# A change to a kernel

A Trainium2 kernel in raw Bass. Each change is traced through the code before it is run; then its result is given, and at the end why.

## The reference

~~~python
import numpy as np
import jax
import jax.numpy as jnp
def _softmax(x, axis=-1):
    return jax.nn.softmax(x, axis=axis)
def _gelu(x):
    return jax.nn.gelu(x, approximate=True)
def _silu(x):
    return jax.nn.silu(x)
def _sigmoid(x):
    return jax.nn.sigmoid(x)
def _layernorm(x, axis=-1, eps=1e-05):
    m = jnp.mean(x, axis=axis, keepdims=True)
    v = jnp.var(x, axis=axis, keepdims=True)
    return (x - m) / jnp.sqrt(v + eps)
def _scatter_add(tgt, idx, src, axis=0):
    return tgt.at[idx].add(src)
def _segment_sum(src, seg, n):
    return jax.ops.segment_sum(src, seg, n)
kernel_name = 'mk_rec_standalone_d1_rec_r8_b4fa67'
def setup_inputs(seed: int=0):
    np.random.seed(seed)
    _w = jnp.asarray
    def _rec_inputs():
        import jax
        import jax.numpy as jnp
        _rk = jax.random.key(seed)
        r_x = -9.29491e-05 + 1.00016 * jax.random.normal(jax.random.fold_in(_rk, 1), (2048, 39, 64), jnp.float32)
        return r_x
    r_x = _rec_inputs()
    def _L0_rec_setup():
        import jax, jax.numpy as jnp
        import numpy as np
        key = jax.random.key(seed)
        ks = jax.random.split(key, 4)
        B, F, D, A = (256, 39, 64, 64)
        x = jax.random.normal(ks[0], (B, F, D), dtype=jnp.float32)
        W_w = jax.random.normal(ks[1], (D, A), dtype=jnp.float32) * (1.0 / np.sqrt(D))
        b_w = jnp.zeros((A,), dtype=jnp.float32)
        W_h = jax.random.normal(ks[2], (A,), dtype=jnp.float32) * (1.0 / np.sqrt(A))
        b_h = jnp.zeros((1,), dtype=jnp.float32)
        W_p = jax.random.normal(ks[3], (D, 1), dtype=jnp.float32) * (1.0 / np.sqrt(D))
        b_p = jnp.zeros((1,), dtype=jnp.float32)
        return {'x': x, 'W_w': W_w, 'b_w': b_w, 'W_h': W_h, 'b_h': b_h, 'W_p': W_p, 'b_p': b_p}
    _L0_rec_all = _L0_rec_setup()
    _L0_rec_in = {k: v for k, v in _L0_rec_all.items() if k in ('W_w', 'b_w', 'W_h', 'b_h', 'W_p', 'b_p')}
    del _L0_rec_all
    return {'r_x': r_x, 'L0_rec_W_w': _L0_rec_in['W_w'], 'L0_rec_b_w': _L0_rec_in['b_w'], 'L0_rec_W_h': _L0_rec_in['W_h'], 'L0_rec_b_h': _L0_rec_in['b_h'], 'L0_rec_W_p': _L0_rec_in['W_p'], 'L0_rec_b_p': _L0_rec_in['b_p']}
def reference(r_x, L0_rec_W_w, L0_rec_b_w, L0_rec_W_h, L0_rec_b_h, L0_rec_W_p, L0_rec_b_p):
    import jax
    import jax.numpy as jnp
    def _L0_rec_ref(x, W_w, b_w, W_h, b_h, W_p, b_p):
        import jax, jax.numpy as jnp
        import numpy as np
        B, F, D = x.shape
        row, col = np.triu_indices(F, k=1)
        ip = x[:, row, :] * x[:, col, :]
        hidden = jax.nn.relu(jnp.einsum('bpd,da->bpa', ip, W_w) + b_w)
        logits = jnp.einsum('bpa,a->bp', hidden, W_h) + b_h[0]
        a = jax.nn.softmax(logits, axis=1)[:, :, None]
        pooled = jnp.sum(a * ip, axis=1)
        return pooled @ W_p + b_p
    y = _L0_rec_ref(r_x, L0_rec_W_w, L0_rec_b_w, L0_rec_W_h, L0_rec_b_h, L0_rec_W_p, L0_rec_b_p)
    return y
_drawn_inputs = setup_inputs
def setup_inputs(seed=0):
    import zlib
    import numpy as np
    out = dict(_drawn_inputs(seed))
    spreads = {'L0_rec_b_w': (0.0, 0.1)}
    factors = {}
    for name, (base, spread) in spreads.items():
        noise = np.random.default_rng([zlib.crc32(name.encode()), seed]).standard_normal(out[name].shape)
        drawn = base * np.exp(spread * noise) if base else spread * noise
        out[name] = jnp.asarray(drawn.astype(out[name].dtype))
    for name, factor in factors.items():
        out[name] = (out[name] * factor).astype(out[name].dtype)
    return out
~~~

## The kernel

This version passes the check below.

~~~python
import concourse.bass as bass
from concourse import mybir
from contextlib import ExitStack
def bass_pairwise_attention_pooling(
    nc: bass.Bass,
    x: bass.AP,
    w_hidden: bass.AP,
    b_hidden: bass.AP,
    w_logit: bass.AP,
    b_logit: bass.AP,
    w_out: bass.AP,
    b_out: bass.AP,
    y: bass.AP,
):
    fp32 = mybir.dt.float32
    ALU = mybir.AluOpType
    ACT = mybir.ActivationFunctionType
    AX = mybir.AxisListType
    BATCHES, FIELDS, D = x.shape
    A = w_hidden.shape[1]
    P = 2 * D
    assert P == 128 and A == D and FIELDS % 2 == 1
    HALF = BATCHES // 2
    OFFSETS = FIELDS // 2
    PAIRS = FIELDS * OFFSETS
    WIDE = FIELDS + OFFSETS
    QUADS = 4
    STEPS = HALF // QUADS
    GROUP_STEPS = P // 2 // QUADS
    GROUPS = STEPS // GROUP_STEPS
    BLOCK_STEPS = 4
    BLOCKS = STEPS // BLOCK_STEPS
    GROUP_BLOCKS = GROUP_STEPS // BLOCK_STEPS
    ROW_DUOS = BLOCK_STEPS * QUADS // 2
    BLOCK_DUOS = 2 * ROW_DUOS
    ROWS = D + FIELDS
    TILE = 32
    LINE = 2 * TILE
    assert D == 2 * TILE and FIELDS >= TILE and WIDE <= LINE
    FIRST_FIELD = FIELDS - TILE
    PIECES = ((FIRST_FIELD, TILE), (0, FIRST_FIELD))
    assert GROUP_BLOCKS == 4
    BANK = 512
    HCOLS = (PAIRS + 1) // 2
    THIRDS = 3
    CHUNKS = THIRDS * BLOCK_STEPS
    ITEMS = CHUNKS + 1
    CROSS_AT = 2
    CHUNK = 2 * PAIRS // THIRDS
    XCOLS = ROW_DUOS * FIELDS
    LOWEST = -3.0e38
    assert XCOLS <= BANK and CHUNK <= BANK and CHUNK * THIRDS == 2 * PAIRS
    SLOTS = (1, 0, 1, 0, 2, 0, 1, 2, 0, 1, 0, 2)
    GRAM_SLOT = 2
    HELD = 7
    def place(item):
        return CROSS_AT if item == "gram" else item + (item >= CROSS_AT)
    def slot_of(item):
        return GRAM_SLOT if item == "gram" else SLOTS[item]
    def reads_before(item, v):
        others = [place(other) for other in (*range(CHUNKS), "gram") if slot_of(other) == slot_of(item)]
        same = [at for at in others if at < place(item)]
        if same:
            return ITEMS * v + max(same) + 1
        if isinstance(v, int) and v == 0:
            return None
        return ITEMS * (v - 1) + max(others) + 1
    FIRST_X = ((0, slice(0, ROW_DUOS), 2), (0, slice(ROW_DUOS, 2 * ROW_DUOS), 0), (1, slice(0, 2 * ROW_DUOS), 2))
    first_x_dram = x.rearrange("(v u b) f d -> u f v b d", v=BLOCKS, u=2)
    x_rows_dram = x.rearrange("(v p h) f (e d) -> h e f v p d", v=BLOCKS, h=2, e=2)
    gram = nc.dram_tensor("gram", [BATCHES, FIELDS, WIDE], fp32, kind="Internal").ap()
    gram_blocks = gram.rearrange("(v u p h) i w -> h u i v p w", h=2, v=BLOCKS, u=2)
    gram_rows = gram.rearrange("(t q h) i w -> h q t (i w)", h=2, q=QUADS)
    y_rows_dram = y.rearrange("(g c) o -> g (c o)", g=GROUPS)
    ctx = ExitStack()
    with ctx:
        def sb(name, shape, dt=fp32):
            return ctx.enter_context(nc.sbuf_tensor(name, shape, dt))
        def ps(name, shape):
            return ctx.enter_context(nc.psum_tensor(name, shape, fp32))
        def sem(name):
            return ctx.enter_context(nc.semaphore(name))
        w_tiles = sb("w_tiles", [P, P])
        b_col = sb("b_col", [P, 1])
        wp_col = sb("wp_col", [P, 1])
        bh_col = sb("bh_col", [P, 1])
        bp_col = sb("bp_col", [P, 1])
        head_cols = sb("head_cols", [P, 2, TILE + GROUP_STEPS - 1])
        head_w = sb("head_w", [P, BLOCK_STEPS, 2, TILE])
        ident = sb("ident", [P, P])
        first_x_rows = sb("first_x_rows", [ROWS, 2 * ROW_DUOS, D])
        x_rows = sb("x_rows", [P, BLOCK_DUOS, 2, TILE])
        x_wide = sb("x_wide", [P, BLOCK_DUOS, LINE])
        x_scaled = sb("x_scaled", [P, BLOCK_DUOS, FIELDS])
        prod = sb("prod", [P, BLOCK_STEPS, QUADS * PAIRS])
        hidden = sb("hidden", [P, BLOCK_STEPS, 2, 2 * PAIRS])
        gram_out = sb("gram_out", [P, 2, 2, ROW_DUOS, WIDE])
        values = sb("values", [P, 2 * HCOLS])
        neg_max = sb("neg_max", [P, 1])
        exp_bias = sb("exp_bias", [P, 1])
        logits_copy = sb("logits_copy", [P, 2, HCOLS])
        exps = sb("exps", [P, 2, HCOLS])
        weighted = sb("weighted", [P, 2 * HCOLS])
        exp_sum = sb("exp_sum", [P, 1])
        pooled = sb("pooled", [P, 1])
        inv_sum = sb("inv_sum", [P, 1])
        y_all = sb("y_all", [P, GROUPS])
        y_rows = sb("y_rows", [GROUPS, P])
        z = ps("z", [P, 3, 2, BANK])
        logits = ps("logits", [P, 2, BANK])
        zeroed = sem("zeroed")
        x_rows_zeroed = sem("x_rows_zeroed")
        z_cleared = sem("z_cleared")
        w_loaded = sem("w_loaded")
        head_cols_loaded = sem("head_cols_loaded")
        b_col_loaded = sem("b_col_loaded")
        wp_col_loaded = sem("wp_col_loaded")
        scalars_loaded = sem("scalars_loaded")
        head_w_ready = sem("head_w_ready")
        ident_ready = sem("ident_ready")
        first_x_loaded = [sem(f"first_x_loaded{i}") for i in range(3)]
        x_loaded = sem("x_loaded")
        x_cols_ready = sem("x_cols_ready")
        x_turned = sem("x_turned")
        x_spread = sem("x_spread")
        act_spread = sem("act_spread")
        x_scaled_ready = sem("x_scaled_ready")
        gram_wrapped = sem("gram_wrapped")
        gram_written = [sem(f"gram_written{i}") for i in range(2)]
        values_loaded = sem("values_loaded")
        first_prod_ready = sem("first_prod_ready")
        prod_ready = sem("prod_ready")
        z_claimed = sem("z_claimed")
        z_ready = sem("z_ready")
        z_read = sem("z_read")
        half_done = sem("half_done")
        logits_done = sem("logits_done")
        logits_opened = sem("logits_opened")
        max_ready = sem("max_ready")
        bias_ready = sem("bias_ready")
        logits_free = sem("logits_free")
        exps_ready = sem("exps_ready")
        pooled_ready = sem("pooled_ready")
        inv_ready = sem("inv_ready")
        y_ready = sem("y_ready")
        y_turned = sem("y_turned")
        y_rows_ready = sem("y_rows_ready")
        y_stored = sem("y_stored")
        N_SCALARS = 2
        GRAM_DMAS = 4
        VALUE_DMAS = 2 * QUADS
        block = ctx.enter_context(nc.Block())
        @block.sync
        def _(sp):
            def load(v):
                if isinstance(v, int) and v == 1:
                    sp.wait_ge(x_rows_zeroed, 1)
                else:
                    sp.wait_ge(x_spread, v + 1)
                for h in range(2):
                    for e in range(2):
                        for j, (first, rows) in enumerate(PIECES):
                            at = h * D + e * TILE
                            sp.dma_start(x_rows[at:at + rows, :, j, :],
                                         x_rows_dram[h, e, first:first + rows, bass.ds(v, 1), :, :]
                                         ).then_inc(x_loaded, 16)
            def write_gram(v, slot):
                sp.wait_ge(gram_wrapped, v + 1)
                for u in range(2):
                    for h in range(2):
                        at = (h ^ u) * D
                        sp.dma_start(gram_blocks[h, u, :, bass.ds(v, 1), :, :],
                                     gram_out[at:at + FIELDS, slot, u, :, :]).then_inc(gram_written[slot], 16)
            def load_values(g):
                if not (isinstance(g, int) and g == 0):
                    sp.wait_ge(pooled_ready, g)
                for written in gram_written:
                    sp.wait_ge(written, 16 * GRAM_DMAS * (GROUP_BLOCKS // 2) * (g + 1))
                for q in range(QUADS):
                    for h in range(2):
                        at = 32 * q + GROUP_STEPS * h
                        first = gram_rows[h, q, bass.ds(GROUP_STEPS * g, GROUP_STEPS), 1:2]
                        bands = bass.AP(first.tensor, first.offset,
                                        [first.ap[0], [WIDE + 1, FIELDS], [1, OFFSETS]])
                        sp.dma_start(values[at:at + GROUP_STEPS, 0:PAIRS].rearrange(
                            "p (i k) -> p i k", k=OFFSETS), bands).then_inc(values_loaded, 16)
            for i, (u, batches, _) in enumerate(FIRST_X):
                sp.dma_start(first_x_rows[u * D:u * D + FIELDS, batches, :],
                             first_x_dram[u, :, 0, batches, :]).then_inc(first_x_loaded[i], 16)
            for h in range(2):
                sp.dma_start(b_col[h * D:(h + 1) * D, :],
                             b_hidden.rearrange("(a o) -> a o", o=1)).then_inc(b_col_loaded, 16)
            for h in range(2):
                sp.dma_start(wp_col[h * D:(h + 1) * D, :], w_out).then_inc(wp_col_loaded, 16)
            sp.wait_ge(zeroed, 1)
            for h in range(2):
                for b in range(2):
                    at = GROUP_STEPS - 1 + GROUP_STEPS * (h ^ b)
                    sp.dma_start(head_cols[h * D:(h + 1) * D, b, at:at + 1],
                                 w_logit.rearrange("(a o) -> a o", o=1)).then_inc(head_cols_loaded, 16)
            for col, scalar in ((bh_col, b_logit), (bp_col, b_out)):
                sp.dma_start(col[:, :],
                             scalar.rearrange("(a o) -> a o", o=1).broadcast_to((P, 1))).then_inc(scalars_loaded, 16)
            load(1)
            def group(g, last=False):
                for m in range(GROUP_BLOCKS):
                    v = GROUP_BLOCKS * g + m
                    write_gram(v, m % 2)
                    if not (last and m >= GROUP_BLOCKS - 2):
                        load(v + 2)
                load_values(g)
            group(0)
            with sp.Fori(1, GROUPS - 1) as g:
                group(g)
            group(GROUPS - 1, last=True)
            sp.wait_ge(y_rows_ready, 1)
            sp.dma_start(y_rows_dram, y_rows[:, :]).then_inc(y_stored, 16)
            sp.wait_ge(y_stored, 16)
        @block.gpsimd
        def _(pool):
            nc.gpsimd.memset(ident[:, :], 0.0).then_inc(ident_ready, 1)
            pool.wait_ge(ident_ready, 1)
            nc.gpsimd.affine_select(out=ident[:, :], in_=ident[:, :], compare_op=ALU.not_equal, fill=1.0, base=0,
                                    pattern=[[-1, P]], channel_multiplier=1).then_inc(ident_ready, 1)
            def place_heads(step):
                pool.wait_ge(logits_done, step - BLOCK_STEPS + 1)
                at = GROUP_STEPS - 1 - step % GROUP_STEPS
                nc.gpsimd.tensor_copy(head_w[:, step % BLOCK_STEPS, :, :],
                                      head_cols[:, :, at:at + TILE]).then_inc(head_w_ready, 1)
            def wrap_gram(v):
                pool.wait_ge(z_read, ITEMS * v + place("gram") + 1)
                rows = gram_out[0:ROWS, v % 2, :, :, :].rearrange("p u d w -> p (u d) w")
                nc.gpsimd.tensor_copy(rows[:, :, FIELDS:WIDE], rows[:, :, 0:OFFSETS]).then_inc(gram_wrapped, 1)
            pool.wait_ge(head_cols_loaded, 16 * 4)
            for step in range(BLOCK_STEPS):
                at = GROUP_STEPS - 1 - step
                nc.gpsimd.tensor_copy(head_w[:, step, :, :], head_cols[:, :, at:at + TILE]).then_inc(head_w_ready, 1)
            wrap_gram(0)
            for step in range(BLOCK_STEPS, STEPS):
                if step % BLOCK_STEPS == BLOCK_STEPS - 1:
                    wrap_gram(step // BLOCK_STEPS)
                place_heads(step)
        @block.vector
        def _(dve):
            nc.vector.memset(head_cols[:, :, :], 0.0).then_inc(zeroed, 1)
            nc.vector.memset(z[TILE:D, GRAM_SLOT, 0, QUADS * FIELDS:XCOLS], 0.0).then_inc(z_cleared, 1)
            nc.vector.memset(x_rows[:, :, 1, :], 0.0).then_inc(x_rows_zeroed, 1)
            nc.vector.memset(values[:, PAIRS:2 * HCOLS], 0.0)
            nc.vector.memset(logits[:, 1, PAIRS - HCOLS:HCOLS], LOWEST).then_inc(logits_free, 1)
            def spread(v):
                dve.wait_ge(x_loaded, 16 * 4 * len(PIECES) * v)
                dve.wait_ge(prod_ready, BLOCK_STEPS * v)
                dve.wait_ge(z_ready, ITEMS * (v - 1) + place("gram") + 1)
                nc.vector.transpose(x_wide[:, :, :].rearrange("p q f -> p (q f)"),
                                    x_rows[:, :, :, :].rearrange("p q j d -> p (q j d)")).then_inc(x_turned, 1)
                dve.wait_ge(x_turned, v)
                nc.vector.tensor_copy(x_wide[:, :, FIELDS:WIDE], x_wide[:, :, 0:OFFSETS]).then_inc(x_spread, 1)
                nc.vector.tensor_scalar(x_scaled[:, :, :], x_wide[:, :, 0:FIELDS], wp_col[:, 0:1], None,
                                        ALU.mult).then_inc(x_scaled_ready, 1)
            def spread_first():
                dve.wait_ge(x_cols_ready, 1)
                cols = z[:, FIRST_X[0][2], 0, 0:QUADS * FIELDS].rearrange("p (q f) -> p q f", f=FIELDS)
                nc.vector.tensor_copy(x_wide[:, 0:QUADS, 0:FIELDS], cols).then_inc(x_spread, 1)
                nc.vector.tensor_copy(x_wide[:, 0:QUADS, FIELDS:WIDE], cols[:, :, 0:OFFSETS]).then_inc(x_spread, 1)
            def multiply(v, i, duos=slice(0, QUADS), ready=prod_ready):
                first, stride, count = QUADS * i + duos.start, duos.step or 1, len(range(QUADS)[duos])
                x0 = x_wide[:, first:first + 1, 0:FIELDS]
                one = bass.AP(x0.tensor, x0.offset, [x0.ap[0], [stride * LINE, count], [1, FIELDS], [0, OFFSETS]])
                x1 = x_wide[:, first:first + 1, 1:1 + FIELDS]
                other = bass.AP(x1.tensor, x1.offset, [x1.ap[0], [stride * LINE, count], [1, FIELDS], [1, OFFSETS]])
                p0 = prod[:, i, PAIRS * duos.start:PAIRS * duos.start + 1]
                out = bass.AP(p0.tensor, p0.offset, [p0.ap[0], [stride * PAIRS, count], [OFFSETS, FIELDS], [1, OFFSETS]])
                if i == 0:
                    dve.wait_ge(x_spread, v + 2)
                if not (isinstance(v, int) and v == 0):
                    dve.wait_ge(z_ready, ITEMS * (v - 1) + place(THIRDS * i + THIRDS - 1) + 1)
                elif i in (1, 2):
                    dve.wait_ge(act_spread, 2 * i)
                nc.vector.tensor_tensor(out, one, other, ALU.mult).then_inc(ready, 1)
            def find_max(g):
                if isinstance(g, int) and g == GROUPS - 1:
                    dve.wait_ge(logits_done, GROUP_STEPS * (g + 1))
                    found = logits[:, :, 0:HCOLS]
                else:
                    dve.wait_ge(logits_free, g + 2)
                    found = logits_copy[:, :, :]
                nc.vector.tensor_reduce(neg_max[:, :], found, AX.XY, ALU.max, negate=True).then_inc(max_ready, 1)
                dve.wait_ge(max_ready, g + 1)
                nc.vector.tensor_scalar(exp_bias[:, :], neg_max[:, :], bh_col[:, 0:1], bh_col[:, 0:1],
                                        ALU.subtract, ALU.add).then_inc(bias_ready, 1)
            def pool_group(g):
                dve.wait_ge(exps_ready, g + 1)
                dve.wait_ge(values_loaded, 16 * VALUE_DMAS * (g + 1))
                nc.vector.tensor_tensor_reduce(out=weighted[:, :], in0=exps[:, :, :].rearrange("p b n -> p (b n)"),
                                               in1=values[:, :], scale=1.0, scalar=0.0,
                                               op0=ALU.mult, op1=ALU.add, accum_out=pooled[:, :]).then_inc(pooled_ready, 1)
                nc.vector.reciprocal(inv_sum[:, :], exp_sum[:, :]).then_inc(inv_ready, 1)
                dve.wait_ge(pooled_ready, g + 1)
                dve.wait_ge(inv_ready, g + 1)
                nc.vector.tensor_scalar(y_all[:, bass.ds(g, 1)], pooled[:, :], inv_sum[:, 0:1], bp_col[:, 0:1],
                                        ALU.mult, ALU.add).then_inc(y_ready, 1)
            def block_work(v, to_max=None, to_pool=None, more=True):
                multiply(v, 0)
                if to_max is not None:
                    find_max(to_max)
                multiply(v, 1)
                multiply(v, 2)
                if to_pool is not None:
                    pool_group(to_pool)
                multiply(v, 3)
                if more:
                    spread(v + 1)
            def group(g):
                block_work(GROUP_BLOCKS * g + 1, to_max=g - 1)
                block_work(GROUP_BLOCKS * g + 2, to_pool=g - 1)
                block_work(GROUP_BLOCKS * g + 3)
                block_work(GROUP_BLOCKS * g + 4)
            spread_first()
            multiply(0, 0, slice(0, QUADS, 2), first_prod_ready)
            multiply(0, 0, slice(1, QUADS, 2))
            for i in range(1, BLOCK_STEPS):
                multiply(0, i)
            dve.wait_ge(wp_col_loaded, 16 * 2)
            spread(1)
            dve.wait_ge(scalars_loaded, 16 * N_SCALARS)
            for v in range(1, GROUP_BLOCKS + 1):
                block_work(v)
            with dve.Fori(1, GROUPS - 1) as g:
                group(g)
            block_work(BLOCKS - 3, to_max=GROUPS - 2)
            block_work(BLOCKS - 2, to_pool=GROUPS - 2)
            block_work(BLOCKS - 1, more=False)
            find_max(GROUPS - 1)
            pool_group(GROUPS - 1)
            dve.wait_ge(y_turned, 1)
            nc.vector.tensor_copy(y_rows[:, :].rearrange("g (t e) -> g t e", t=GROUP_STEPS),
                                  z[0:GROUPS, 0, 0, 0:P].rearrange("g (e t) -> g t e", t=GROUP_STEPS)
                                  ).then_inc(y_rows_ready, 1)
        @block.scalar
        def _(act):
            def spread_rest():
                for i, (u, batches, slot) in enumerate(FIRST_X[1:]):
                    first, end = batches.start // 2, batches.stop // 2
                    act.wait_ge(x_cols_ready, i + 2)
                    cols = z[:, slot, u, first * FIELDS:end * FIELDS].rearrange("p (q f) -> p q f", f=FIELDS)
                    wide = x_wide[:, ROW_DUOS * u + first:ROW_DUOS * u + end, :]
                    nc.scalar.copy(wide[:, :, 0:FIELDS], cols).then_inc(act_spread, 1)
                    nc.scalar.copy(wide[:, :, FIELDS:WIDE], cols[:, :, 0:OFFSETS]).then_inc(act_spread, 1)
            def rectify(v, j):
                i, k = j // THIRDS, j % THIRDS
                if k == 0 and not (isinstance(v, int) and v == 0):
                    act.wait_ge(logits_done, BLOCK_STEPS * (v - 1) + i + 1)
                act.wait_ge(z_ready, ITEMS * v + place(j) + 1)
                nc.scalar.activation(hidden[:, i, :, CHUNK * k:CHUNK * (k + 1)], z[:, slot_of(j), :, 0:CHUNK],
                                     ACT.Relu, bias=b_col[:, 0:1]).then_inc(z_read, 1)
            def copy_gram(v, slot, writes):
                act.wait_ge(z_ready, ITEMS * v + place("gram") + 1)
                if not (isinstance(writes, int) and writes == 0):
                    act.wait_ge(gram_written[slot], 16 * GRAM_DMAS * writes)
                nc.scalar.copy(gram_out[0:ROWS, slot, :, :, 0:FIELDS],
                               z[0:ROWS, GRAM_SLOT, :, 0:XCOLS].rearrange("p u (d f) -> p u d f", f=FIELDS)
                               ).then_inc(z_read, 1)
            def copy_logits(g):
                act.wait_ge(logits_opened, g + 2)
                if not (isinstance(g, int) and g == 0):
                    act.wait_ge(exps_ready, g)
                nc.scalar.copy(logits_copy[:, :, :], logits[:, :, 0:HCOLS]).then_inc(logits_free, 1)
            def exponentials(g, taken):
                act.wait_ge(bias_ready, g + 1)
                if not (isinstance(g, int) and g == 0):
                    act.wait_ge(pooled_ready, g)
                    act.wait_ge(inv_ready, g)
                nc.scalar.activation(exps[:, :, :], taken, ACT.Exp, bias=exp_bias[:, 0:1],
                                     accum_out=exp_sum[:, :]).then_inc(exps_ready, 1)
            def block_work(v, slot, writes, to_copy=None, to_exp=None):
                for j in range(CHUNKS):
                    rectify(v, j)
                    if j == CROSS_AT - 1:
                        copy_gram(v, slot, writes)
                    if j == 4 and to_copy is not None:
                        copy_logits(to_copy)
                    if j == 9 and to_exp is not None:
                        exponentials(to_exp, logits_copy[:, :, :])
            for h in range(2):
                for c in range(2):
                    act.dma_start(w_tiles[h * D:(h + 1) * D, c * A:(c + 1) * A], w_hidden).then_inc(w_loaded, 16)
            spread_rest()
            act.wait_ge(x_spread, 2)
            act.wait_ge(act_spread, 4)
            act.wait_ge(wp_col_loaded, 16 * 2)
            nc.scalar.mul(x_scaled[:, :, :], x_wide[:, :, 0:FIELDS], wp_col[:, 0:1]).then_inc(x_scaled_ready, 1)
            act.wait_ge(b_col_loaded, 16 * 2)
            block_work(0, 0, 0)
            block_work(1, 1, 0)
            block_work(2, 0, 1)
            block_work(3, 1, 1)
            with act.Fori(1, GROUPS - 1) as g:
                for m in range(GROUP_BLOCKS):
                    block_work(GROUP_BLOCKS * g + m, m % 2, GROUP_BLOCKS // 2 * g + m // 2,
                               to_copy=g - 1 if m == 0 else None, to_exp=g - 1 if m == 1 else None)
            for m in range(GROUP_BLOCKS):
                v = BLOCKS - GROUP_BLOCKS + m
                block_work(v, m % 2, v // 2, to_copy=GROUPS - 2 if m == 0 else None,
                           to_exp=GROUPS - 2 if m == 1 else None)
            exponentials(GROUPS - 1, logits[:, :, 0:HCOLS])
        @block.tensor
        def _(pe):
            def transpose(slot, u, duos):
                rows = slice(u * D, u * D + FIELDS)
                for d in duos:
                    duo = first_x_rows[rows, 2 * d:2 * d + 2, :].rearrange("f h d -> f (h d)")
                    last = nc.tensor.matmul(z[:, slot, u, FIELDS * d:FIELDS * (d + 1)], duo, ident[rows, rows],
                                            is_transpose=True, start=True, stop=True, tile_position=(u * D, 0))
                last.then_inc(x_cols_ready, 1)
            def gram_matrices(v):
                for d in range(ROW_DUOS):
                    for u in range(2):
                        for h in range(2):
                            row, col, duo = h * D, (h ^ u) * D, u * ROW_DUOS + d
                            last = nc.tensor.matmul(z[col:col + FIELDS, GRAM_SLOT, u, FIELDS * d:FIELDS * (d + 1)],
                                                    x_scaled[row:row + D, duo, :], x_wide[row:row + D, duo, 0:FIELDS],
                                                    start=True, stop=True, tile_position=(row, col))
                last.then_inc(z_ready, 1)
            def chunk(v, j):
                i, k = j // THIRDS, j % THIRDS
                for a in range(0, A, TILE):
                    for b in range(2):
                        for h in range(2):
                            row, col, first = h * D, (h ^ b) * A + a, 2 * PAIRS * b + CHUNK * k
                            last = nc.tensor.matmul(z[col:col + TILE, slot_of(j), b, 0:CHUNK],
                                                    w_tiles[row:row + D, col:col + TILE],
                                                    prod[row:row + D, i, first:first + CHUNK],
                                                    start=True, stop=True, tile_position=(row, col))
                last.then_inc(z_ready, 1)
            def hidden_layer(v, j):
                i, k = j // THIRDS, j % THIRDS
                if isinstance(v, int) and v == 0 and i == 0:
                    pe.wait_ge(first_prod_ready if k == 0 else prod_ready, 1)
                elif k == 0:
                    pe.wait_ge(prod_ready, BLOCK_STEPS * v + i + 1)
                before = reads_before(j, v)
                if before is not None:
                    pe.wait_ge(z_read, before)
                elif j == 1:
                    pe.wait_ge(act_spread, 2)
                nc.tensor.sem_inc(z_claimed, 1)
                chunk(v, j)
            def cross_work(v):
                j = CROSS_AT
                pe.wait_ge(x_scaled_ready, v + 1)
                if j % THIRDS == 0:
                    pe.wait_ge(prod_ready, BLOCK_STEPS * v + j // THIRDS + 1)
                if isinstance(v, int) and v == 0:
                    pe.wait_ge(x_spread, 2)
                    pe.wait_ge(act_spread, 4)
                else:
                    pe.wait_ge(z_read, reads_before("gram", v))
                pe.wait_ge(z_read, reads_before(j, v))
                nc.tensor.sem_inc(z_claimed, 1)
                gram_matrices(v)
                chunk(v, j)
            def open_logits():
                for b in range(2):
                    for q in range(QUADS):
                        last = nc.tensor.matmul(logits[TILE * q:TILE * (q + 1), b, HCOLS + 1:HCOLS + 3],
                                                w_tiles[b * D:(b + 1) * D, 0:TILE], w_tiles[b * D:(b + 1) * D, 0:2],
                                                start=True, stop=True, skip_group_check=True,
                                                tile_position=(b * D, TILE * q))
                last.then_inc(logits_opened, 1)
            def logit_half(e, half):
                for q in range(QUADS):
                    for c in range(2):
                        part, row, b = half ^ c, c * A, q // 2
                        first, cols = q % 2 * PAIRS + part * HCOLS, HCOLS - part
                        last = nc.tensor.matmul(logits[TILE * q:TILE * (q + 1), part, 0:cols],
                                                head_w[row:row + A, e, b, :],
                                                hidden[row:row + A, e, b, first:first + cols],
                                                start=False, stop=True, skip_group_check=True,
                                                tile_position=(row, TILE * q))
                return last
            def first_half(v, i):
                pe.wait_ge(head_w_ready, BLOCK_STEPS * v + i + 1)
                pe.wait_ge(z_read, ITEMS * v + place(THIRDS * i + THIRDS - 1) + 1)
                nc.tensor.sem_inc(z_claimed, 1)
                logit_half(i, i % 2).then_inc(half_done, 1)
            def second_half(v, i):
                pe.wait_ge(half_done, BLOCK_STEPS * v + i + 1)
                nc.tensor.sem_inc(z_claimed, 1)
                logit_half(i, 1 - i % 2).then_inc(logits_done, 1)
            def block_work(v, following=True):
                def chunks(*js):
                    for j in js:
                        if j >= HELD:
                            hidden_layer(v, j)
                        elif following:
                            hidden_layer(v + 1, j)
                chunks(7)
                pe.wait_ge(logits_free, v // GROUP_BLOCKS + 1)
                first_half(v, 0)
                chunks(8)
                second_half(v, 0)
                chunks(9)
                first_half(v, 1)
                chunks(10, 11)
                second_half(v, 1)
                chunks(0)
                first_half(v, 2)
                chunks(1)
                second_half(v, 2)
                if following:
                    cross_work(v + 1)
                chunks(3)
                first_half(v, 3)
                chunks(4)
                second_half(v, 3)
                if following:
                    with pe.If(v % GROUP_BLOCKS == GROUP_BLOCKS - 1):
                        open_logits()
                chunks(5, 6)
            pe.wait_ge(ident_ready, 2)
            pe.wait_ge(z_cleared, 1)
            for i, (u, batches, slot) in enumerate(FIRST_X):
                pe.wait_ge(first_x_loaded[i], 16)
                transpose(slot, u, range(batches.start // 2, batches.stop // 2))
            pe.wait_ge(w_loaded, 16 * 4)
            for j in range(CROSS_AT):
                hidden_layer(0, j)
            cross_work(0)
            pe.wait_ge(logits_free, 1)
            nc.tensor.sem_inc(z_claimed, 1)
            open_logits()
            for j in range(CROSS_AT + 1, HELD):
                hidden_layer(0, j)
            with pe.Fori(0, BLOCKS - 1) as v:
                block_work(v)
            block_work(BLOCKS - 1, following=False)
            pe.wait_ge(y_ready, GROUPS)
            nc.tensor.matmul(z[0:GROUPS, 0, 0, 0:P], y_all[:, :], ident[:, :],
                             is_transpose=True, start=True, stop=True).then_inc(y_turned, 1)
_INS = ['r_x', 'L0_rec_W_w', 'L0_rec_b_w', 'L0_rec_W_h', 'L0_rec_b_h', 'L0_rec_W_p', 'L0_rec_b_p']
_OUTS = [((2048, 1), 'float32')]
def kernel(**inputs):
    import numpy as _np
    import concourse.bacc as _bacc
    from concourse import mybir as _mybir
    from concourse.bass_utils import run_bass_kernel_spmd as _run
    nc = _bacc.Bacc("TRN2", target_bir_lowering=False, num_devices=1)
    arrays, args = {}, []
    for name in _INS:
        a = _np.ascontiguousarray(inputs[name])
        arrays[f"in_{name}_dram"] = a
        args.append(nc.dram_tensor(f"in_{name}_dram", a.shape, _mybir.dt.from_np(a.dtype), kind="ExternalInput").ap())
    for i, (shape, dtype) in enumerate(_OUTS):
        dt = _mybir.dt.from_np(_np.dtype(dtype))
        args.append(nc.dram_tensor(f"out_{i}_dram", shape, dt, kind="ExternalOutput").ap())
    bass_pairwise_attention_pooling(nc, *args)
    r = _run(nc, [arrays], core_ids=[0])
    return r.results[0]["out_0_dram"]
~~~

## The check

Each version is built for the chip and then run in the instruction-level simulator with its race detector on. The run must end, and the outputs must be finite and agree with the reference within bounds. A version can fail by a data race, a semaphore race, a deadlock, NaN or inf, wrong values, a read of memory that it has not written, or a refusal by the build. The simulator fills memory that was never written with NaN and refuses most reads of bytes that still belong to an earlier tile.

## Change 1, to the kernel above

~~~diff
--- before.py
+++ after.py
@@ -414,23 +414,24 @@
                 last.then_inc(x_cols_ready, 1)
             def gram_matrices(v):
                 for d in range(ROW_DUOS):
-                    for u in range(2):
+                    for col in (0, D):
                         for h in range(2):
-                            row, col, duo = h * D, (h ^ u) * D, u * ROW_DUOS + d
+                            row, u = h * D, h ^ (col // D)
+                            duo = u * ROW_DUOS + d
                             last = nc.tensor.matmul(z[col:col + FIELDS, GRAM_SLOT, u, FIELDS * d:FIELDS * (d + 1)],
                                                     x_scaled[row:row + D, duo, :], x_wide[row:row + D, duo, 0:FIELDS],
                                                     start=True, stop=True, tile_position=(row, col))
                 last.then_inc(z_ready, 1)
             def chunk(v, j):
                 i, k = j // THIRDS, j % THIRDS
-                for a in range(0, A, TILE):
-                    for b in range(2):
-                        for h in range(2):
-                            row, col, first = h * D, (h ^ b) * A + a, 2 * PAIRS * b + CHUNK * k
-                            last = nc.tensor.matmul(z[col:col + TILE, slot_of(j), b, 0:CHUNK],
-                                                    w_tiles[row:row + D, col:col + TILE],
-                                                    prod[row:row + D, i, first:first + CHUNK],
-                                                    start=True, stop=True, tile_position=(row, col))
+                for col in range(0, 2 * A, TILE):
+                    for h in range(2):
+                        row, b = h * D, h ^ (col // A)
+                        first = 2 * PAIRS * b + CHUNK * k
+                        last = nc.tensor.matmul(z[col:col + TILE, slot_of(j), b, 0:CHUNK],
+                                                w_tiles[row:row + D, col:col + TILE],
+                                                prod[row:row + D, i, first:first + CHUNK],
+                                                start=True, stop=True, tile_position=(row, col))
                 last.then_inc(z_ready, 1)
             def hidden_layer(v, j):
                 i, k = j // THIRDS, j % THIRDS
@@ -478,22 +479,35 @@
                                                 start=False, stop=True, skip_group_check=True,
                                                 tile_position=(row, TILE * q))
                 return last
-            def first_half(v, i):
+            def last_block():
+                v = BLOCKS - 1
+                hidden_layer(v, 7)
+                pe.wait_ge(logits_free, GROUPS)
+                first_half(v, 0)
+                hidden_layer(v, 8)
+                second_half(v, 0)
+                hidden_layer(v, 9)
+                hidden_layer(v, 10)
+                first_half(v, 1)
+                first_half(v, 2, 1)
+                hidden_layer(v, 11)
+                second_half(v, 1)
+                second_half(v, 2, 1)
+                first_half(v, 3, 0)
+                second_half(v, 3, 0)
+            def first_half(v, i, half=None):
                 pe.wait_ge(head_w_ready, BLOCK_STEPS * v + i + 1)
                 pe.wait_ge(z_read, ITEMS * v + place(THIRDS * i + THIRDS - 1) + 1)
                 nc.tensor.sem_inc(z_claimed, 1)
-                logit_half(i, i % 2).then_inc(half_done, 1)
-            def second_half(v, i):
+                logit_half(i, i % 2 if half is None else half).then_inc(half_done, 1)
+            def second_half(v, i, half=None):
                 pe.wait_ge(half_done, BLOCK_STEPS * v + i + 1)
                 nc.tensor.sem_inc(z_claimed, 1)
-                logit_half(i, 1 - i % 2).then_inc(logits_done, 1)
-            def block_work(v, following=True):
+                logit_half(i, 1 - (i % 2 if half is None else half)).then_inc(logits_done, 1)
+            def block_work(v):
                 def chunks(*js):
                     for j in js:
-                        if j >= HELD:
-                            hidden_layer(v, j)
-                        elif following:
-                            hidden_layer(v + 1, j)
+                        hidden_layer(v if j >= HELD else v + 1, j)
                 chunks(7)
                 pe.wait_ge(logits_free, v // GROUP_BLOCKS + 1)
                 first_half(v, 0)
@@ -507,15 +521,13 @@
                 first_half(v, 2)
                 chunks(1)
                 second_half(v, 2)
-                if following:
-                    cross_work(v + 1)
+                cross_work(v + 1)
                 chunks(3)
                 first_half(v, 3)
                 chunks(4)
                 second_half(v, 3)
-                if following:
-                    with pe.If(v % GROUP_BLOCKS == GROUP_BLOCKS - 1):
-                        open_logits()
+                with pe.If(v % GROUP_BLOCKS == GROUP_BLOCKS - 1):
+                    open_logits()
                 chunks(5, 6)
             pe.wait_ge(ident_ready, 2)
             pe.wait_ge(z_cleared, 1)
@@ -533,7 +545,7 @@
                 hidden_layer(0, j)
             with pe.Fori(0, BLOCKS - 1) as v:
                 block_work(v)
-            block_work(BLOCKS - 1, following=False)
+            last_block()
             pe.wait_ge(y_ready, GROUPS)
             nc.tensor.matmul(z[0:GROUPS, 0, 0, 0:P], y_all[:, :], ident[:, :],
                              is_transpose=True, start=True, stop=True).then_inc(y_turned, 1)
~~~

### Trace

1. The diff, hunk by hunk.
- `gram_matrices`: the loop over `u` becomes a loop over `col in (0, D)`, with `u = h ^ (col // D)`. It touches `z` slot 2, banks u=0 and 1, and `z_ready`.
- `chunk`: the loops `a, b, h` become `col, h`, with `b = h ^ (col // A)`. It touches the `z` slots, `w_tiles` and `prod`.
- `last_block` is new. It touches `hidden_layer`, `logits`, `half_done`, `logits_done` and `logits_free`.
- `first_half` and `second_half` take an optional `half`, which selects the row tile that feeds each logits bank.
- `block_work` loses `following`, so its remaining calls always include the next block's chunks, `cross_work` and the `If`.
- The last call becomes `last_block()`.

2. Constants: BATCHES 2048, HALF 1024, STEPS 256, GROUP_STEPS 16, GROUPS 16, BLOCKS 64, PAIRS 741, HCOLS 371, CHUNK 494, ITEMS 13. In the last block v = 63.

3. Does `gram_matrices` still produce the same four products per d? The old order as (row, col, u) was (0,0,0), (64,64,0), (0,64,1), (64,0,1). The new order is (0,0,0), (64,0,1), (0,64,1), (64,64,0). The set and the `duo` values agree. Each bank × quadrant keeps one row tile: bank 0 takes row 0 at col 0 and row 64 at col 64, and bank 1 takes the opposite. The Trainium skill's PSUM page reports a collision for two TensorE writes from different row tiles into one bank × quadrant. Neighbours (64,0,1) and (0,64,1) share a bank but not a quadrant. The increment sits on the last matmul, and the TensorE page states that matmuls complete in program order. This place closes.

4. Does `chunk` cover the same eight tiles? New cols 0, 32 give b = h, and cols 64, 96 give b = 1 - h. The old `(h ^ b) * A + a` gives col 0 or 32 when h equals b, and 64 or 96 otherwise. `first = 1482*b + 494*k` is unchanged. For col 64, h 0: row 0, b 1, output `z[64:96, slot, 1, 0:494]`, weights `w_tiles[0:64, 64:96]`. Those weights are a loaded copy of W. Bank b at a given col always comes from row tile b ^ (col // A), the same as gram's mapping, so reuse of slot 2 does not change the row tile either. This place closes.

5. Names: `last_block` is defined before `first_half` and `second_half`, but is called only after both exist. `hidden_layer(v if j >= HELD else v + 1, j)` equals the old true branch. For loop trips v = 0, 30 and 62 nothing else changes; trip 62 issues chunks 0 to 6 and gram of block 63, leaving 7 to 11 for `last_block`.

6. Can `last_block` deadlock? Its waits at v = 63 (13v = 819):
- Chunk 7, slot 2: the previous reader is chunk 4, place 5, so z_read 825. Chunk 4 is already issued.
- `logits_free` 16: one memset increment plus copies for g = 0 to 14 make 16.
- First half 0: z_read 819+4 = 823, head_w_ready 253.
- Chunk 8, slot 0: after chunk 5, z_read 826. Chunk 9, slot 1: after chunk 6, z_read 827, prod_ready 256. Chunk 10, slot 0: after chunk 8, z_read 829.
- First half 1: z_read 826. First half 2: z_read 829, meaning the relu of chunk 8, which is already issued.
- Chunk 11, slot 2: after chunk 7, z_read 828. First half 3: z_read 832, after chunk 11.
ScalarE's `rectify(63, 9)` waits on logits_done 252, reached by block 62. GPSIMD's step 255 waits on logits_done 252 and, through `wrap_gram(63)`, on gram 63. Both are supplied by block 62's PE work. No cycle exists.

7. Are the sums complete? Every step i issues one first and one complementary second half: step 0 halves 0/1, step 1 halves 1/0, step 2 halves 1/0, step 3 halves 0/1. `logits_done` rises to 256, which `find_max(15)` waits for. The additions arrive in another order, which changes at most rounding. Each hidden slice is complete under its z_read wait. Totals agree.

8. Row tiles in `logits`. The line `part, row, b = half ^ c, c * A, q // 2` gives half 0: row 0 into bank 0, row 64 into bank 1. Half 1 gives row 64 into bank 0, row 0 into bank 1. Every change of half therefore changes the row tile writing each bank × quadrant. In the old order the sequence is 0,1 | 1,0 | 0,1 | 1,0, and every change has `pe.wait_ge(half_done, BLOCK_STEPS * v + i + 1)` on the immediately preceding logits half. `open_logits` uses row b into bank b, matching the half 0 on each side of it.

9. The new order in block 63, with `half_done` values after each completes:
- first(0) half 0, 253
- second(0) half 1, waits 253
- first(1) half 1, 254
- first(2) half 1, 255
- chunk 11
- second(1) half 0, waits 254
- second(2) half 0, waits 255
- first(3) half 0, 256
- second(3) half 1, waits 256

The change 1 to 0 occurs at second(1). Is first(2), the last half-1 writer, known to be complete? The wait is for 63*4 + 1 + 1 = 254, which first(1) alone satisfies. First(2) supplies 255, awaited only by second(2), after second(1) has already been issued.

10. Does anything between supply that order? Chunk 11 waits on z_read 828, the relu of chunk 7, which depends on neither logits half. It then writes `z` slot 2 and increments `z_ready`, on which second(1) does not wait. `sem_inc(z_claimed, 1)` is awaited nowhere. The eight chunk matmuls occupy the same row tiles and probably separate the accesses in time, and completion is in program order. However, the tile-packing section lets different row tiles overlap, and the PSUM page places synchronisation between row tiles on software.

11. The concrete pair: first(2), q = 0, c = 1 writes `logits[0:32, 0, 0:371]` from row 64. Second(1), q = 0, c = 0 writes the same range from row 0. Both are read-modify accumulations (`start=False`) of the same bytes. No semaphore orders them. The 0 to 1 change at second(3) waits for 256, which first(3) posts after all earlier matmuls, so that one is sound.

12. Could the shared counter itself be faulty? All `half_done` increments come from TensorE in order, and thresholds are monotone, so no foreign increment meets a wait. The count is merely too low for the new order.

13. Weighing: reorders, deadlock, coverage and counts close. The one open place is second(1) against first(2) in the two logits banks, where the threshold 254 predates the extra half. The forecast is a data race between row tiles there. The doubt is whether the intervening chunk 11 counts as ordering for the detector; if it does, the values come out right and the version passes.

Verdict before the run: it fails with a data race (chance of passing: 42 in 100).

### Result

The version failed with a data race.

~~~text
PsumBankConflict: PSUM bank conflict (core 0): PE WRITE(logits) and the earlier PE WRITE(logits) both use PSUM bank 6, partitions 0-31, and nothing orders them: the earlier instruction is PE instruction #12386 and engine PE is only synchronized with PE instructions through #12384. PSUM collision: two Tensor Engine matmuls from different row tiles (stationary operands at SBUF partitions 64 and 0, tiling mode 64x32) write the same PSUM bank quadrant (partitions 0-31 and 0-31) without ordering. The PE array runs different row tiles of one tiling mode concurrently; on trn2 this is NRT error 1004 (PSUM_COLLISION) at 4 or more fp32 columns per matmul and silently wrong sums at 1-2 columns.
Prior Instruction I-2610 :  PE Matmult out=[dt.float32@logits_set:[[1024, 32], [1, 371]]] in=[dt.float32@hidden_set+764712:[[11856, 64], [1, 371]], dt.float32@head_w_set+16512:[[256, 64], [1, 32]]] start_tensor_calc=False stop_tensor_calc=True tile_size=(64, 32) tile_position=(64, 0) 
Current Instruction I-2629 :  PE Matmult out=[dt.float32@logits_set:[[1024, 32], [1, 371]]] in=[dt.float32@hidden_set+2964:[[11856, 64], [1, 371]], dt.float32@head_w_set+64:[[256, 64], [1, 32]]] start_tensor_calc=False stop_tensor_calc=True tile_size=(64, 32) tile_position=(0, 0) 
~~~

## Trying a fix

Steps 9 to 11 found it. I-2610 is `first_half(v, 2, 1)`, row tile 64; I-2629 is `second_half(v, 1)`, row tile 0. Both write bank 6, partitions 0-31. The count 254 covers PE only through #12384, not #12386. A repair can supply the wait for 255.

~~~diff
--- before.py
+++ after.py
@@ -492,4 +492,5 @@
                 first_half(v, 2, 1)
                 hidden_layer(v, 11)
+                pe.wait_ge(half_done, BLOCK_STEPS * v + 2 + 1)
                 second_half(v, 1)
                 second_half(v, 2, 1)
~~~

The 255th increment sits on the last matmul of `first_half(v, 2, 1)`, so the wait orders every half-1 write before `second_half(v, 1)`. That half is issued earlier, so no deadlock arises. The only later switch of row tile, at `second_half(v, 3, 0)`, already waits for 256. No count changes. A second fault hidden behind the first remains possible but unlikely, since the `z` mapping of row tiles is unchanged. Chance of passing: 94 in 100.

The patched version passed the check.

The pass confirms that the wait for 255 orders `second_half(v, 1)` behind `first_half(v, 2, 1)`; the patched version was not run on a chip. The patch cures the fault and keeps the new order of issue. It gives up only the overlap of those two halves, and the waits for 254 and 255 after it become redundant. By the code, issuing `second_half(v, 2, 1)` before `second_half(v, 1)` would serve too; that was not run.

## Why change 1 failed

Different row tiles of one tiling mode that write one PSUM bank and quadrant need ordering by software, as the message and the Trainium skill's PSUM page state. Before the change, the order of `block_work` protected these lines: each change of half waits for the half just before it. Overlap on a chip was not tried: the rest of that half and eight chunk matmuls lie between, so harm there is unclear.

The trace in hindsight. The forecast was right. Step 9 decided it, by writing down the `half_done` values and finding 254 where 255 was needed; step 11 named the pair of the message. Step 10's "probably separate the accesses in time" was a guess about timing and stays open for a chip. The result settles the doubt of step 13: chunk 11 in between does not count as ordering for the checker. The patched version's pass agrees with steps 3 to 7, which closed the reordered loops, the waits and the sums.

To carry over. When matmul groups that share a PSUM bank and quadrant are reissued in another order, recount for each change of row tile whether the awaited semaphore value includes the group issued last, not merely the one the wait was written for.
